# A change to a kernel

A Trainium2 kernel in Tile for eight cores. Each change is traced through the code before it is run; then its result is given, and at the end why.

## The inputs

From the reference program:

~~~python
kernel_name = 'mk_prb_d1_jaxref_r8_6be1d0'
_drawn_inputs = setup_float32
def setup_float32(seed: int=0):
    np.random.seed(seed)
    _w = jnp.asarray
    def _L0_attn_setup():
        import jax, jax.numpy as jnp
        import numpy as np
        import math
        HIDDEN = 128
        HEADS = 16
        HEAD_DIM = HIDDEN // HEADS
        B, S = (2, 256)
        def _xavier(key, shape):
            fan_in, fan_out = (shape[1], shape[0])
            limit = math.sqrt(6.0 / (fan_in + fan_out))
            return jax.random.uniform(key, shape, jnp.float32, -limit, limit)
        key = jax.random.key(0)
        ks = jax.random.split(key, 5)
        x = jax.random.normal(ks[0], (B, S, HIDDEN), jnp.float32)
        Wq = _xavier(ks[1], (HIDDEN, HIDDEN))
        Wk = _xavier(ks[2], (HIDDEN, HIDDEN))
        Wv = _xavier(ks[3], (HIDDEN, HIDDEN))
        Wo = _xavier(ks[4], (HIDDEN, HIDDEN))
        bq = jnp.zeros((HIDDEN,), jnp.float32)
        bk = jnp.zeros((HIDDEN,), jnp.float32)
        bv = jnp.zeros((HIDDEN,), jnp.float32)
        bo = jnp.zeros((HIDDEN,), jnp.float32)
        return {'x': x, 'Wq': Wq, 'bq': bq, 'Wk': Wk, 'bk': bk, 'Wv': Wv, 'bv': bv, 'Wo': Wo, 'bo': bo}
    _L0_attn_in = _L0_attn_setup()
    def _L0_ffn_setup():
        import jax, jax.numpy as jnp
        import numpy as np
        key = jax.random.key(0)
        k1, k2, k3 = jax.random.split(key, 3)
        B, T, D, E = (4, 256, 128, 8)
        x = jax.random.normal(k1, (B, T, D), dtype=jnp.float32)
        gate_w = jax.random.normal(k2, (E, D), dtype=jnp.float32) * (1.0 / np.sqrt(D))
        bound = float(np.sqrt(6.0 / (D + D)))
        We = jax.random.uniform(k3, (E, D, D), dtype=jnp.float32, minval=-bound, maxval=bound)
        return {'x': x, 'gate_w': gate_w, 'We': We}
    _L0_ffn_in = _L0_ffn_setup()
    _d = {'L0_attn_x': _L0_attn_in['x'], 'L0_attn_Wq': _L0_attn_in['Wq'], 'L0_attn_bq': _L0_attn_in['bq'], 'L0_attn_Wk': _L0_attn_in['Wk'], 'L0_attn_bk': _L0_attn_in['bk'], 'L0_attn_Wv': _L0_attn_in['Wv'], 'L0_attn_bv': _L0_attn_in['bv'], 'L0_attn_Wo': _L0_attn_in['Wo'], 'L0_attn_bo': _L0_attn_in['bo'], 'L0_ffn_gate_w': _L0_ffn_in['gate_w'], 'L0_ffn_We': _L0_ffn_in['We']}
    _x0 = _d['L0_attn_x']
    _d['L0_attn_x'] = jax.random.normal(jax.random.fold_in(jax.random.key(0), 1), (32, 256, 128), dtype=_x0.dtype)
    del _x0
    return _d
def setup_float32(seed=0):
    import zlib
    import numpy as np
    out = dict(_drawn_inputs(seed))
    spreads = {'L0_attn_bq': (0.0, 0.582),
     'L0_attn_bk': (0.0, 0.8),
     'L0_attn_bv': (0.0, 0.1),
     'L0_attn_bo': (0.0, 0.1)}
    factors = {}
    for name, (base, spread) in spreads.items():
        noise = np.random.default_rng([zlib.crc32(name.encode()), seed]).standard_normal(out[name].shape)
        drawn = base * np.exp(spread * noise) if base else spread * noise
        out[name] = jnp.asarray(drawn.astype(out[name].dtype))
    for name, factor in factors.items():
        out[name] = (out[name] * factor).astype(out[name].dtype)
    return out
def setup_inputs():
    return {k: jnp.asarray(v).astype(jnp.bfloat16) for k, v in setup_float32(0).items()}
~~~

## The kernel

This version passes the check below.

~~~python
import numpy as np
import ml_dtypes
from concourse import mybir
import concourse.bass as bass
from concourse.libnrt import (
    PhysicalAddress,
    get_dma_mask_from_physical,
    logical_to_physical_core_id,
)
BF = mybir.dt.bfloat16
F32 = mybir.dt.float32
AF = mybir.ActivationFunctionType
OP = mybir.AluOpType
AX = mybir.AxisListType
NEG = -1e30
def input_shard_spec():
    return {"L0_attn_x": (("core_a", "core_b", "hbm"), None, None)}
def bc(ap, axis, n):
    ap = ap.unsqueeze(axis)
    shape = list(ap.shape)
    shape[axis] = n
    return ap.to_broadcast(shape)
def constants():
    p = np.arange(128)
    ident = np.eye(128)
    r = p % 32
    col = np.arange(128)
    maskl = (r[:, None] == (col % 32)[None, :]).astype(np.float64)
    nat = 2 * (r % 16) + r // 16
    maskr = np.where(nat[:, None] > nat[None, 0:32], NEG, 0.0)
    ones_bd = (p[:, None] // 32 == np.arange(32)[None, :] // 8).astype(np.float64)
    kmask = ((p[:, None] % 32) // 8 == np.arange(4)[None, :]).astype(np.float64)
    vmask = (p[:, None] // 32 == np.arange(4)[None, :]).astype(np.float64)
    selbo = np.zeros((128, 128))
    selbo[11, :] = 1.0
    ones = np.ones((128, 128))
    parts = dict(ident=ident, maskl=maskl, maskr=maskr, ones_bd=ones_bd, kmask=kmask,
                 vmask=vmask, selbo=selbo, ones=ones)
    off, o = {}, 0
    for k, v in parts.items():
        off[k] = (o, o + v.shape[1])
        o += v.shape[1]
    blob = np.concatenate(list(parts.values()), axis=1).astype(ml_dtypes.bfloat16)
    return blob, off
FILLS = [[0, 1], [2, 3, 4], [5, 6, 7]]
def kernel(tc, ins, outs):
    nc = tc.nc
    x = ins["L0_attn_x"]
    out = outs[0]
    blob, off = constants()
    blob_d = nc.inline_tensor(blob.view(np.uint8), name="cblob").bitcast(BF)
    NB = blob.shape[1]
    scale = float(1.0 / np.sqrt(8.0))
    nc.scalar.preload_act_table_set("natural_log_exp_and_others")
    wscr = nc.dram_tensor("wscr", [64, 128], BF)
    with tc.sbuf_pool(name="sb", bufs=1) as sb, tc.sbuf_pool(name="eb", bufs=4) as eb, \
            tc.psum_pool(name="ps", bufs=1) as ps:
        def T(shape, dt, name):
            return sb.tile(shape, dt, name=name)
        xt = T([128, 4, 2, 128], BF, "xt")
        cb = T([128, NB], BF, "cb")
        rows = T([12, 128], BF, "rows")
        w4 = T([128, 4, 128], BF, "w4")
        we = T([128, 8, 128], BF, "we")
        C = {k: cb[:, a:b] for k, (a, b) in off.items()}
        for b in range(4):
            nc.sync.dma_start(out=xt[:, b].rearrange("p t d -> p (t d)"),
                              in_=x[b].rearrange("(p t) d -> p (t d)", t=2))
        nc.scalar.dma_start(out=cb[:], in_=blob_d[:, :])
        for i, n in enumerate(["Wq", "Wk", "Wv", "Wo"]):
            nc.sync.dma_start(out=w4[:, i], in_=ins["L0_attn_" + n][:, :])
        nc.gpsimd.dma_start(out=rows[0:8, :], in_=ins["L0_ffn_gate_w"][:, :])
        for i, n in enumerate(["bq", "bk", "bv", "bo"]):
            nc.gpsimd.dma_start(out=rows[8 + i:9 + i, :], in_=ins["L0_attn_" + n][:].unsqueeze(0))
        nc.sync.dma_start(out=we[:], in_=ins["L0_ffn_We"][:, :, :].rearrange("e d m -> d e m"))
        S = [ps.tile([128, 2, 512], F32, name=f"S{i}") for i in range(2)]
        AV = ps.tile([128, 512], F32, name="AV")
        PT = ps.tile([128, 8, 128], BF, name="PT")
        QK = ps.tile([128, 512], F32, name="QK")
        FV = ps.tile([128, 512], F32, name="FV")
        stats = T([128, 8, 6], F32, "stats")
        mv = T([128, 8, 2], F32, "mv")
        lnv = T([128, 8], F32, "lnv")
        rstd = T([128, 8], F32, "rstd")
        epsc = T([128, 1], F32, "epsc")
        nc.vector.memset(epsc[:], 1e-5)
        xn = T([128, 8, 128], BF, "xn")
        xT = T([128, 8, 128], BF, "xT")
        xnT = T([128, 4, 8, 2, 16], BF, "xnT")
        wT = T([128, 4, 128], BF, "wT")
        gT = T([128, 8], BF, "gT")
        bT = T([128, 4], F32, "bT")
        bqs = T([128, 1], F32, "bqs")
        bvb = T([128, 128], BF, "bvb")
        QT = T([128, 4, 256], BF, "QT")
        KT = T([128, 4, 8, 32], BF, "KT")
        Kz = T([128, 4, 8, 4, 32], BF, "Kz")
        Vc = T([128, 4, 32, 8], BF, "Vc")
        Vx = T([128, 4, 32, 4, 8], BF, "Vx")
        attnT = T([128, 4, 256], BF, "attnT")
        rec = T([128, 256], F32, "rec")
        xc = T([128, 4, 256], F32, "xc")
        cbc = T([128, 128], F32, "cbc")
        wbt = T([128, 8, 8, 128], BF, "wbt")
        xs = T([128, 8, 8, 128], BF, "xs")
        yo = T([128, 4, 256], BF, "yo")
        recv = T([128, 8, 4, 256], BF, "recv")
        mm = nc.tensor.matmul
        def ln(b):
            for t in range(2):
                i = 2 * b + t
                nc.vector.bn_stats(stats[:, i], xt[:, b, t])
                nc.vector.bn_aggr(mv[:, i], stats[:, i])
            s = slice(2 * b, 2 * b + 2)
            nc.scalar.activation(lnv[:, s], mv[:, s, 1], AF.Ln, bias=epsc[:], scale=1.0)
            nc.scalar.activation(rstd[:, s], lnv[:, s], AF.Exp, scale=-0.5)
            for t in range(2):
                i = 2 * b + t
                nc.vector.tensor_scalar(xn[:, i], xt[:, b, t], mv[:, i, 0:1], rstd[:, i:i + 1],
                                        OP.subtract, OP.mult)
        def xTrans(b):
            for t in range(2):
                nc.tensor.transpose(PT[:, t], xt[:, b, t], C["ident"])
            nc.scalar.activation(xT[:, 2 * b:2 * b + 2], PT[:, 0:2], AF.Copy)
        def xnTrans(b):
            for t in range(2):
                nc.tensor.transpose(PT[:, 4 + t], xn[:, 2 * b + t], C["ident"])
            nc.vector.tensor_copy(xnT[:, b].rearrange("d k t p -> d t k p"),
                                  PT[:, 4:6].rearrange("d t (k p) -> d t k p", p=16))
        def weights():
            nc.tensor.transpose(PT[:, 7, 0:12], rows[:], C["ident"][0:12, 0:12])
            nc.vector.tensor_copy(gT[:], PT[:, 7, 0:8])
            nc.vector.tensor_copy(bT[:], PT[:, 7, 8:12])
            nc.vector.tensor_scalar(bqs[:], bT[:, 0:1], scale, None, OP.mult)
            qkb = QK[:].bitcast(BF).rearrange("p (a b) -> p a b", b=128)
            for i in range(4):
                nc.tensor.transpose(qkb[:, i], w4[:, i], C["ident"])
            nc.vector.tensor_copy(wT[:], qkb[:, 0:4])
        def qkv(b):
            r = xnT[:, b].rearrange("d k t p -> d (k t p)")
            mm(QK[:, 0:256], lhsT=wT[:, 0], rhs=r, start=True, stop=True)
            mm(QK[:, 256:512], lhsT=wT[:, 1], rhs=r, start=True, stop=True)
            nc.scalar.activation(QT[:, b], QK[:, 0:256], AF.Identity, bias=bqs[:], scale=scale)
            nc.vector.tensor_scalar(KT[:, b].rearrange("d k p -> d (k p)"), QK[:, 256:512],
                                    bT[:, 1:2], None, OP.add)
            nc.vector.tensor_tensor(Kz[:, b], bc(KT[:, b], 2, 4),
                                    bc(bc(C["kmask"], 1, 8), 3, 32), OP.mult)
            wv = wT[:, 2].rearrange("d (s j e) -> d j s e", s=4, j=4)
            for kb in range(8):
                l = xnT[:, b, kb].rearrange("d t p -> d (t p)")
                for j in range(4):
                    mm(FV[32 * j:32 * j + 32, 32 * kb:32 * kb + 32], lhsT=l, rhs=wv[:, j],
                       start=(kb == 0), stop=(kb == 7), skip_group_check=True)
            nc.vector.tensor_copy(Vc[:, b].rearrange("p a e -> p (a e)"), FV[:, 0:256])
            nc.gpsimd.tensor_tensor(Vx[:, b], bc(Vc[:, b], 2, 4),
                                    bc(bc(C["vmask"], 1, 32), 3, 8), OP.mult)
        def gates():
            for i in range(8):
                mm(AV[:, 8 * i:8 * i + 8], lhsT=xT[:, i], rhs=gT[:], start=(i == 0), stop=(i == 7),
                   skip_group_check=True)
            mm(AV[:, 64:72], lhsT=C["ones"], rhs=gT[:], start=False, stop=True, skip_group_check=True)
            z0 = T([128, 8, 8], F32, "z0")
            G = T([128, 8], F32, "G")
            nc.vector.tensor_copy(z0[:], AV[:, 0:64])
            nc.vector.tensor_copy(G[:], AV[:, 64:72])
            mg = T([128, 8, 8], F32, "mg")
            v1 = T([128, 8], F32, "v1")
            v2 = T([128, 8], F32, "v2")
            eq = T([128, 8, 8], F32, "eq")
            z2 = T([128, 8, 8], F32, "z2")
            sel = T([128, 8, 8], F32, "sel")
            ez = T([128, 8, 8], F32, "ez")
            sm = T([128, 8], F32, "sm")
            rs = T([128, 8], F32, "rs")
            wb = T([128, 8, 8], BF, "wb")
            V = nc.vector
            V.tensor_tensor(mg[:], bc(mv[:, :, 0], 2, 8), bc(G[:], 1, 8), OP.mult)
            V.tensor_tensor(z0[:], z0[:], mg[:], OP.subtract)
            V.tensor_reduce(v1[:], z0[:], AX.X, OP.max)
            V.tensor_tensor(z0[:], z0[:], bc(v1[:], 2, 8), OP.subtract)
            V.tensor_scalar(eq[:], z0[:], 0.0, -3e38, OP.is_ge, OP.mult)
            V.tensor_tensor(z2[:], z0[:], eq[:], OP.add)
            V.tensor_reduce(v2[:], z2[:], AX.X, OP.max)
            V.tensor_tensor(sel[:], z0[:], bc(v2[:], 2, 8), OP.is_ge)
            V.tensor_tensor(z0[:], z0[:], bc(rstd[:], 2, 8), OP.mult)
            nc.scalar.activation(ez[:], z0[:], AF.Exp)
            V.tensor_tensor(ez[:], ez[:], sel[:], OP.mult)
            V.tensor_reduce(sm[:], ez[:], AX.X, OP.add)
            V.reciprocal(rs[:], sm[:])
            V.tensor_tensor(wb[:], ez[:], bc(rs[:], 2, 8), OP.mult)
            nc.tensor.transpose(PT[0:64, 6], wb[:].rearrange("p a e -> p (a e)"), C["ident"])
            wts = T([64, 128], BF, "wts")
            V.tensor_copy(wts[:], PT[0:64, 6])
            nc.sync.dma_start(out=wscr[:, :], in_=wts[:])
            for h in range(2):
                nc.sync.dma_start(
                    out=wbt[:, 4 * h:4 * h + 4].rearrange("p a e q -> p (a e q)"),
                    in_=wscr[32 * h:32 * h + 32, :].rearrange("a q -> (a q)").partition_broadcast(128))
        def xscale(b):
            for i in (2 * b, 2 * b + 1):
                nc.vector.tensor_tensor(xs[:, i].rearrange("d e (k p) -> d e k p", p=16),
                                        bc(xnT[:, i // 2, :, i % 2], 1, 8),
                                        wbt[:, i].rearrange("d e (k p) -> d e k p", p=16), OP.mult)
        def resid():
            nc.vector.tensor_copy(bvb[:], bT[:, 2:3].to_broadcast([128, 128]))
            mm(FV[:, 256:384], lhsT=bvb[:], rhs=wT[:, 3], start=True, stop=False)
            mm(FV[:, 256:384], lhsT=C["selbo"][0:12, :], rhs=rows[:], start=False, stop=True)
            nc.vector.tensor_copy(cbc[:], FV[:, 256:384])
            for b in range(4):
                nc.gpsimd.tensor_tensor(xc[:, b].rearrange("p (t d) -> p t d", t=2), xt[:, b],
                                        bc(cbc[:], 1, 2), OP.add)
        fill_no = [0]
        def fill(b, f, pr):
            st = S[fill_no[0] % 2]
            fill_no[0] += 1
            o = 0
            for n, kb in enumerate(FILLS[f]):
                W = 256 - 32 * kb
                for i in range(2):
                    s = 2 * pr + i
                    R = slice(32 * s, 32 * s + 32)
                    mm(st[:, i, o:o + W], lhsT=Kz[R, b, kb].rearrange("p j k -> p (j k)"),
                       rhs=QT[R, b, 32 * kb:256], start=(n == 0), stop=False, skip_group_check=True)
                for i in range(2):
                    s = 2 * pr + i
                    R = slice(32 * s, 32 * s + 32)
                    mm(st[:, i, o:o + 32], lhsT=C["maskl"][R, :], rhs=C["maskr"][R, :],
                       start=False, stop=True, skip_group_check=True)
                o += W
            e = eb.tile([128, 2, 480], BF, name="e")
            nc.scalar.activation(e[:, :, 0:o], st[:, :, 0:o], AF.Exp)
            return e
        def av(b, f, pr, e):
            o = 0
            for kb in FILLS[f]:
                W = 256 - 32 * kb
                for i in range(2):
                    s = 2 * pr + i
                    R = slice(32 * s, 32 * s + 32)
                    mm(AV[R, 32 * kb:256],
                       lhsT=Vx[:, b, 4 * kb + s].rearrange("p j e -> p (j e)"), rhs=e[:, i, o:o + W],
                       start=(kb == 0), stop=False, skip_group_check=True)
                for i in range(2):
                    s = 2 * pr + i
                    R = slice(32 * s, 32 * s + 32)
                    mm(AV[R, 256 + 32 * kb:512],
                       lhsT=C["ones_bd"], rhs=e[:, i, o:o + W],
                       start=False, stop=(kb == 7), skip_group_check=True)
                o += W
        def norm(b):
            nc.vector.reciprocal(rec[:], AV[:, 256:512])
            nc.vector.tensor_tensor(attnT[:, b].rearrange("d (t k p) -> d k t p", t=2, p=16),
                                    AV[:, 0:256].rearrange("d (k t p) -> d k t p", t=2, p=16),
                                    rec[:].rearrange("d (k t p) -> d k t p", t=2, p=16), OP.mult)
        def ffn(b):
            for t in range(2):
                i = 2 * b + t
                o = FV[:, 256 + 128 * t:384 + 128 * t]
                for e in range(8):
                    mm(o, lhsT=xs[:, i, e], rhs=we[:, e], start=(t == 0 and e == 0), stop=False,
                       skip_group_check=True)
        def wo(b):
            for t in range(2):
                o = FV[:, 256 + 128 * t:384 + 128 * t]
                mm(o, lhsT=attnT[:, b, 128 * t:128 * t + 128], rhs=wT[:, 3],
                   start=False, stop=True, skip_group_check=True)
            nc.vector.tensor_tensor(yo[:, b], FV[:, 256:512], xc[:, b], OP.add)
        with tc.collective(replica_groups=[list(range(8))], shared_outs=[recv[:]], sems=4) as cc:
            ln(0)
            xTrans(0)
            weights()
            xnTrans(0)
            qkv(0)
            for b in range(1, 4):
                ln(b)
                xTrans(b)
            gates()
            resid()
            for b in range(4):
                prev = None
                if b < 3:
                    xnTrans(b + 1)
                for f in range(3):
                    for pr in range(2):
                        e = fill(b, f, pr)
                        if prev:
                            av(*prev)
                        prev = (b, f, pr, e)
                if b < 3:
                    qkv(b + 1)
                av(*prev)
                norm(b)
                xscale(b)
                ffn(b)
                wo(b)
            ov = out[:, :, :].rearrange("(r b) (p t) d -> p r b (t d)", b=4, t=2)
            for arm in tc.SwitchCoreId([mybir.EngineType.Pool, mybir.EngineType.SP], n=256):
                rank = arm.logical % 8
                me = logical_to_physical_core_id(arm.logical, arm.node_id_4)
                base = arm.logical - rank
                root = logical_to_physical_core_id(base, arm.node_id_4)
                pa = PhysicalAddress.from_phys(root, node_id=arm.node_id_4)
                if rank == 0:
                    masks = [get_dma_mask_from_physical(
                        logical_to_physical_core_id(base + r, arm.node_id_4), root) for r in range(1, 8)]
                    total = sum(bin(m).count("1") for m in masks)
                    cc.wait_entry_barrier(synchronizes=[recv[:]])
                    for b in range(4):
                        nc.sync.dma_start(out=ov[:, 0, b], in_=yo[:, b])
                        cc.wait_inc(cc.sems[b], total, acquire=[recv[:, 1:8, b]])
                        nc.sync.dma_start(out=ov[:, 1:8, b], in_=recv[:, 1:8, b])
                else:
                    mask = get_dma_mask_from_physical(me, root)
                    for b in range(4):
                        cc.remote_dma(recv[:, rank, b], yo[:, b], remote_sem=cc.sems[b], pid=pa.pnc,
                                      routing_id=pa.rid, dma_engine_mask=mask)
~~~

## The check

Each version is built for the chip and then run in the instruction-level simulator with its race detector on. The run must end, and the outputs must be finite and agree with the reference within bounds. A version can fail by a data race, a semaphore race, a deadlock, NaN or inf, wrong values, a read of memory that it has not written, or a refusal by the build. The simulator fills memory that was never written with NaN and refuses most reads of bytes that still belong to an earlier tile. Tile gives a tile its slot at its first write; tiles of one tag take their slots in the order in which the code first writes them, while other ready work may be reordered; a deadlock over slots is found when the kernel is built.

## Change 1, to the kernel above

~~~diff
--- before.py
+++ after.py
@@ -28,13 +28,12 @@
     maskl = (r[:, None] == (col % 32)[None, :]).astype(np.float64)
     nat = 2 * (r % 16) + r // 16
     maskr = np.where(nat[:, None] > nat[None, 0:32], NEG, 0.0)
-    ones_bd = (p[:, None] // 32 == np.arange(32)[None, :] // 8).astype(np.float64)
-    kmask = ((p[:, None] % 32) // 8 == np.arange(4)[None, :]).astype(np.float64)
+    kmask = ((p[:, None] % 32) // 8 == np.arange(128)[None, :] // 32).astype(np.float64)
     vmask = (p[:, None] // 32 == np.arange(4)[None, :]).astype(np.float64)
     selbo = np.zeros((128, 128))
-    selbo[11, :] = 1.0
+    selbo[9, :] = 1.0
     ones = np.ones((128, 128))
-    parts = dict(ident=ident, maskl=maskl, maskr=maskr, ones_bd=ones_bd, kmask=kmask,
+    parts = dict(ident=ident, maskl=maskl, maskr=maskr, kmask=kmask,
                  vmask=vmask, selbo=selbo, ones=ones)
     off, o = {}, 0
     for k, v in parts.items():
@@ -42,7 +41,8 @@
         o += v.shape[1]
     blob = np.concatenate(list(parts.values()), axis=1).astype(ml_dtypes.bfloat16)
     return blob, off
-FILLS = [[0, 1], [2, 3, 4], [5, 6, 7]]
+CHUNKS = [[0, 4], [1, 3], [2, 5, 6, 7]]
+PIECES = {0: [(0, 128)], 1: [(32, 32), (64, 64)], 2: [(64, 64)], 3: [(96, 32)]}
 def kernel(tc, ins, outs):
     nc = tc.nc
     x = ins["L0_attn_x"]
@@ -59,25 +59,37 @@
             return sb.tile(shape, dt, name=name)
         xt = T([128, 4, 2, 128], BF, "xt")
         cb = T([128, NB], BF, "cb")
-        rows = T([12, 128], BF, "rows")
+        rows = T([10, 128], BF, "rows")
         w4 = T([128, 4, 128], BF, "w4")
         we = T([128, 8, 128], BF, "we")
         C = {k: cb[:, a:b] for k, (a, b) in off.items()}
-        for b in range(4):
-            nc.sync.dma_start(out=xt[:, b].rearrange("p t d -> p (t d)"),
-                              in_=x[b].rearrange("(p t) d -> p (t d)", t=2))
-        nc.scalar.dma_start(out=cb[:], in_=blob_d[:, :])
-        for i, n in enumerate(["Wq", "Wk", "Wv", "Wo"]):
+        rowsA = T([2, 128], BF, "rowsA")
+        def xload(b0, b1):
+            nc.sync.dma_start(out=xt[:, b0:b1].rearrange("p b t d -> p b (t d)"),
+                              in_=x[b0:b1].rearrange("b (p t) d -> p b (t d)", t=2))
+        def wload(i, n):
             nc.sync.dma_start(out=w4[:, i], in_=ins["L0_attn_" + n][:, :])
+        xload(0, 1)
+        nc.sync.dma_start(out=cb[:], in_=blob_d[:, :])
+        wload(0, "Wq")
+        wload(1, "Wk")
+        for i, n in enumerate(["bq", "bk"]):
+            nc.sync.dma_start(out=rowsA[i:i + 1, :], in_=ins["L0_attn_" + n][:].unsqueeze(0))
+        xload(1, 4)
         nc.gpsimd.dma_start(out=rows[0:8, :], in_=ins["L0_ffn_gate_w"][:, :])
-        for i, n in enumerate(["bq", "bk", "bv", "bo"]):
+        for i, n in enumerate(["bv", "bo"]):
             nc.gpsimd.dma_start(out=rows[8 + i:9 + i, :], in_=ins["L0_attn_" + n][:].unsqueeze(0))
+        wload(2, "Wv")
+        wload(3, "Wo")
         nc.sync.dma_start(out=we[:], in_=ins["L0_ffn_We"][:, :, :].rearrange("e d m -> d e m"))
-        S = [ps.tile([128, 2, 512], F32, name=f"S{i}") for i in range(2)]
-        AV = ps.tile([128, 512], F32, name="AV")
-        PT = ps.tile([128, 8, 128], BF, name="PT")
-        QK = ps.tile([128, 512], F32, name="QK")
+        SA = ps.tile([128, 3, 512], F32, name="SA")
+        SB = ps.tile([128, 2, 512], F32, name="SB")
+        AV = ps.tile([128, 2, 4, 4, 9], F32, name="AV")
+        MI = ps.tile([128, 512], F32, name="MI")
         FV = ps.tile([128, 512], F32, name="FV")
+        MIb = MI[:].bitcast(BF).rearrange("p (a b) -> p a b", b=128)
+        FVb = FV[:].bitcast(BF).rearrange("p (a b) -> p a b", b=128)
+        SBb = SB[:].rearrange("p a b -> p (a b)").bitcast(BF).rearrange("p (a b) -> p a b", b=128)
         stats = T([128, 8, 6], F32, "stats")
         mv = T([128, 8, 2], F32, "mv")
         lnv = T([128, 8], F32, "lnv")
@@ -94,11 +106,13 @@
         bvb = T([128, 128], BF, "bvb")
         QT = T([128, 4, 256], BF, "QT")
         KT = T([128, 4, 8, 32], BF, "KT")
-        Kz = T([128, 4, 8, 4, 32], BF, "Kz")
-        Vc = T([128, 4, 32, 8], BF, "Vc")
-        Vx = T([128, 4, 32, 4, 8], BF, "Vx")
+        Kz = T([128, 4, 8, 128], BF, "Kz")
+        Vc = T([128, 4, 32, 9], BF, "Vc")
+        Vx = T([128, 4, 32, 4, 9], BF, "Vx")
+        vm = T([128, 4], F32, "vm")
+        at = T([128, 4, 2, 128], BF, "at")
         attnT = T([128, 4, 256], BF, "attnT")
-        rec = T([128, 256], F32, "rec")
+        rec = T([128, 4, 2, 16], F32, "rec")
         xc = T([128, 4, 256], F32, "xc")
         cbc = T([128, 128], F32, "cbc")
         wbt = T([128, 8, 8, 128], BF, "wbt")
@@ -120,49 +134,58 @@
                                         OP.subtract, OP.mult)
         def xTrans(b):
             for t in range(2):
-                nc.tensor.transpose(PT[:, t], xt[:, b, t], C["ident"])
-            nc.scalar.activation(xT[:, 2 * b:2 * b + 2], PT[:, 0:2], AF.Copy)
+                nc.tensor.transpose(FVb[:, t], xt[:, b, t], C["ident"])
+            nc.scalar.activation(xT[:, 2 * b:2 * b + 2], FVb[:, 0:2], AF.Copy)
         def xnTrans(b):
             for t in range(2):
-                nc.tensor.transpose(PT[:, 4 + t], xn[:, 2 * b + t], C["ident"])
+                nc.tensor.transpose(MIb[:, t], xn[:, 2 * b + t], C["ident"])
             nc.vector.tensor_copy(xnT[:, b].rearrange("d k t p -> d t k p"),
-                                  PT[:, 4:6].rearrange("d t (k p) -> d t k p", p=16))
-        def weights():
-            nc.tensor.transpose(PT[:, 7, 0:12], rows[:], C["ident"][0:12, 0:12])
-            nc.vector.tensor_copy(gT[:], PT[:, 7, 0:8])
-            nc.vector.tensor_copy(bT[:], PT[:, 7, 8:12])
+                                  MIb[:, 0:2].rearrange("d t (k p) -> d t k p", p=16))
+        def wqk():
+            for i in range(2):
+                nc.tensor.transpose(SBb[:, i], w4[:, i], C["ident"])
+            nc.scalar.activation(wT[:, 0:2], SBb[:, 0:2], AF.Copy)
+            nc.tensor.transpose(SBb[:, 8, 0:2], rowsA[:], C["ident"][0:2, 0:2])
+            nc.vector.tensor_copy(bT[:, 0:2], SBb[:, 8, 0:2])
             nc.vector.tensor_scalar(bqs[:], bT[:, 0:1], scale, None, OP.mult)
-            qkb = QK[:].bitcast(BF).rearrange("p (a b) -> p a b", b=128)
-            for i in range(4):
-                nc.tensor.transpose(qkb[:, i], w4[:, i], C["ident"])
-            nc.vector.tensor_copy(wT[:], qkb[:, 0:4])
-        def qkv(b):
+        def wvo():
+            for i in range(2, 4):
+                nc.tensor.transpose(SBb[:, i], w4[:, i], C["ident"])
+            nc.scalar.activation(wT[:, 2:4], SBb[:, 2:4], AF.Copy)
+            nc.gpsimd.memset(Vc[:, :, :, 8:9], 1.0)
+            nc.vector.tensor_copy(vm[:], C["vmask"])
+        def wgate():
+            nc.tensor.transpose(FVb[:, 7, 0:10], rows[:], C["ident"][0:10, 0:10])
+            nc.vector.tensor_copy(gT[:], FVb[:, 7, 0:8])
+            nc.vector.tensor_copy(bT[:, 2:4], FVb[:, 7, 8:10])
+        def qk(b):
             r = xnT[:, b].rearrange("d k t p -> d (k t p)")
-            mm(QK[:, 0:256], lhsT=wT[:, 0], rhs=r, start=True, stop=True)
-            mm(QK[:, 256:512], lhsT=wT[:, 1], rhs=r, start=True, stop=True)
-            nc.scalar.activation(QT[:, b], QK[:, 0:256], AF.Identity, bias=bqs[:], scale=scale)
-            nc.vector.tensor_scalar(KT[:, b].rearrange("d k p -> d (k p)"), QK[:, 256:512],
+            mm(MI[:, 0:256], lhsT=wT[:, 0], rhs=r, start=True, stop=True)
+            mm(MI[:, 256:512], lhsT=wT[:, 1], rhs=r, start=True, stop=True)
+            nc.vector.tensor_scalar(KT[:, b].rearrange("d k p -> d (k p)"), MI[:, 256:512],
                                     bT[:, 1:2], None, OP.add)
-            nc.vector.tensor_tensor(Kz[:, b], bc(KT[:, b], 2, 4),
-                                    bc(bc(C["kmask"], 1, 8), 3, 32), OP.mult)
+            nc.scalar.activation(QT[:, b], MI[:, 0:256], AF.Identity, bias=bqs[:], scale=scale)
+            nc.vector.tensor_tensor(Kz[:, b].rearrange("p k (j c) -> p k j c", j=4), bc(KT[:, b], 2, 4),
+                                    bc(C["kmask"].rearrange("p (j c) -> p j c", j=4), 1, 8), OP.mult)
+        def vproj(b):
             wv = wT[:, 2].rearrange("d (s j e) -> d j s e", s=4, j=4)
             for kb in range(8):
                 l = xnT[:, b, kb].rearrange("d t p -> d (t p)")
                 for j in range(4):
-                    mm(FV[32 * j:32 * j + 32, 32 * kb:32 * kb + 32], lhsT=l, rhs=wv[:, j],
+                    mm(MI[32 * j:32 * j + 32, 32 * kb:32 * kb + 32], lhsT=l, rhs=wv[:, j],
                        start=(kb == 0), stop=(kb == 7), skip_group_check=True)
-            nc.vector.tensor_copy(Vc[:, b].rearrange("p a e -> p (a e)"), FV[:, 0:256])
-            nc.gpsimd.tensor_tensor(Vx[:, b], bc(Vc[:, b], 2, 4),
-                                    bc(bc(C["vmask"], 1, 32), 3, 8), OP.mult)
+            nc.vector.tensor_copy(Vc[:, b, :, 0:8], MI[:, 0:256].rearrange("p (a e) -> p a e", e=8))
+            for j in range(4):
+                nc.gpsimd.tensor_scalar(Vx[:, b, :, j], Vc[:, b], vm[:, j:j + 1], 1.0, OP.mult, OP.mult)
         def gates():
             for i in range(8):
-                mm(AV[:, 8 * i:8 * i + 8], lhsT=xT[:, i], rhs=gT[:], start=(i == 0), stop=(i == 7),
+                mm(FV[:, 128 + 8 * i:136 + 8 * i], lhsT=xT[:, i], rhs=gT[:], start=(i == 0), stop=(i == 7),
                    skip_group_check=True)
-            mm(AV[:, 64:72], lhsT=C["ones"], rhs=gT[:], start=False, stop=True, skip_group_check=True)
+            mm(FV[:, 192:200], lhsT=C["ones"], rhs=gT[:], start=False, stop=True, skip_group_check=True)
             z0 = T([128, 8, 8], F32, "z0")
             G = T([128, 8], F32, "G")
-            nc.vector.tensor_copy(z0[:], AV[:, 0:64])
-            nc.vector.tensor_copy(G[:], AV[:, 64:72])
+            nc.vector.tensor_copy(z0[:], FV[:, 128:192])
+            nc.vector.tensor_copy(G[:], FV[:, 192:200])
             mg = T([128, 8, 8], F32, "mg")
             v1 = T([128, 8], F32, "v1")
             v2 = T([128, 8], F32, "v2")
@@ -188,70 +211,76 @@
             V.tensor_reduce(sm[:], ez[:], AX.X, OP.add)
             V.reciprocal(rs[:], sm[:])
             V.tensor_tensor(wb[:], ez[:], bc(rs[:], 2, 8), OP.mult)
-            nc.tensor.transpose(PT[0:64, 6], wb[:].rearrange("p a e -> p (a e)"), C["ident"])
+            nc.tensor.transpose(FVb[0:64, 6], wb[:].rearrange("p a e -> p (a e)"), C["ident"])
             wts = T([64, 128], BF, "wts")
-            V.tensor_copy(wts[:], PT[0:64, 6])
+            V.tensor_copy(wts[:], FVb[0:64, 6])
             nc.sync.dma_start(out=wscr[:, :], in_=wts[:])
-            for h in range(2):
+            for h in range(4):
                 nc.sync.dma_start(
-                    out=wbt[:, 4 * h:4 * h + 4].rearrange("p a e q -> p (a e q)"),
-                    in_=wscr[32 * h:32 * h + 32, :].rearrange("a q -> (a q)").partition_broadcast(128))
+                    out=wbt[:, 2 * h:2 * h + 2].rearrange("p a e q -> p (a e q)"),
+                    in_=wscr[16 * h:16 * h + 16, :].rearrange("a q -> (a q)").partition_broadcast(128))
         def xscale(b):
             for i in (2 * b, 2 * b + 1):
-                nc.vector.tensor_tensor(xs[:, i].rearrange("d e (k p) -> d e k p", p=16),
+                eng = nc.vector if i % 4 != 3 else nc.gpsimd
+                eng.tensor_tensor(xs[:, i].rearrange("d e (k p) -> d e k p", p=16),
                                         bc(xnT[:, i // 2, :, i % 2], 1, 8),
                                         wbt[:, i].rearrange("d e (k p) -> d e k p", p=16), OP.mult)
         def resid():
             nc.vector.tensor_copy(bvb[:], bT[:, 2:3].to_broadcast([128, 128]))
             mm(FV[:, 256:384], lhsT=bvb[:], rhs=wT[:, 3], start=True, stop=False)
-            mm(FV[:, 256:384], lhsT=C["selbo"][0:12, :], rhs=rows[:], start=False, stop=True)
+            mm(FV[:, 256:384], lhsT=C["selbo"][0:10, :], rhs=rows[:], start=False, stop=True)
             nc.vector.tensor_copy(cbc[:], FV[:, 256:384])
             for b in range(4):
                 nc.gpsimd.tensor_tensor(xc[:, b].rearrange("p (t d) -> p t d", t=2), xt[:, b],
                                         bc(cbc[:], 1, 2), OP.add)
-        fill_no = [0]
-        def fill(b, f, pr):
-            st = S[fill_no[0] % 2]
-            fill_no[0] += 1
+        def fill(g, chunks):
+            st = (SA, SB)[g % 2]
+            m = len(chunks)
+            os_ = [0] * m
+            depth = max(len(CHUNKS[c]) for (_, c, _) in chunks)
+            for n in range(depth):
+                for i, (b, c, s) in enumerate(chunks):
+                    if n >= len(CHUNKS[c]):
+                        continue
+                    kb = CHUNKS[c][n]
+                    W = 256 - 32 * kb
+                    R = slice(32 * s, 32 * s + 32)
+                    mm(st[:, i, os_[i]:os_[i] + W], lhsT=Kz[R, b, kb], rhs=QT[R, b, 32 * kb:256],
+                       start=(n == 0), stop=False, skip_group_check=True)
+                for i, (b, c, s) in enumerate(chunks):
+                    if n >= len(CHUNKS[c]):
+                        continue
+                    R = slice(32 * s, 32 * s + 32)
+                    mm(st[:, i, os_[i]:os_[i] + 32], lhsT=C["maskl"][R, :], rhs=C["maskr"][R, :],
+                       start=False, stop=True, skip_group_check=True)
+                    os_[i] += 256 - 32 * CHUNKS[c][n]
+            e = eb.tile([128, 3, 384], BF, name="e")
+            nc.scalar.activation(e[:, 0:m], st[:, 0:m, 0:384], AF.Exp)
+            return e
+        def av(chunk, ei):
+            b, c, s = chunk
             o = 0
-            for n, kb in enumerate(FILLS[f]):
-                W = 256 - 32 * kb
-                for i in range(2):
-                    s = 2 * pr + i
-                    R = slice(32 * s, 32 * s + 32)
-                    mm(st[:, i, o:o + W], lhsT=Kz[R, b, kb].rearrange("p j k -> p (j k)"),
-                       rhs=QT[R, b, 32 * kb:256], start=(n == 0), stop=False, skip_group_check=True)
-                for i in range(2):
-                    s = 2 * pr + i
-                    R = slice(32 * s, 32 * s + 32)
-                    mm(st[:, i, o:o + 32], lhsT=C["maskl"][R, :], rhs=C["maskr"][R, :],
-                       start=False, stop=True, skip_group_check=True)
-                o += W
-            e = eb.tile([128, 2, 480], BF, name="e")
-            nc.scalar.activation(e[:, :, 0:o], st[:, :, 0:o], AF.Exp)
-            return e
-        def av(b, f, pr, e):
-            o = 0
-            for kb in FILLS[f]:
-                W = 256 - 32 * kb
-                for i in range(2):
-                    s = 2 * pr + i
-                    R = slice(32 * s, 32 * s + 32)
-                    mm(AV[R, 32 * kb:256],
-                       lhsT=Vx[:, b, 4 * kb + s].rearrange("p j e -> p (j e)"), rhs=e[:, i, o:o + W],
-                       start=(kb == 0), stop=False, skip_group_check=True)
-                for i in range(2):
-                    s = 2 * pr + i
-                    R = slice(32 * s, 32 * s + 32)
-                    mm(AV[R, 256 + 32 * kb:512],
-                       lhsT=C["ones_bd"], rhs=e[:, i, o:o + W],
-                       start=False, stop=(kb == 7), skip_group_check=True)
-                o += W
+            for kb in CHUNKS[c]:
+                for t in range(2):
+                    m0 = max(0, kb - 4 * t)
+                    if m0 > 3:
+                        continue
+                    for p0, M in PIECES[m0]:
+                        q = o + 128 * t + p0 - 32 * kb
+                        mm(AV[p0:p0 + M, t, s], lhsT=ei[:, q:q + M], rhs=Vx[:, b, 4 * kb + s],
+                           start=(c == 0 and s == 0 and kb == 0 and t == 0), stop=False, skip_group_check=True)
+                o += 256 - 32 * kb
         def norm(b):
-            nc.vector.reciprocal(rec[:], AV[:, 256:512])
-            nc.vector.tensor_tensor(attnT[:, b].rearrange("d (t k p) -> d k t p", t=2, p=16),
-                                    AV[:, 0:256].rearrange("d (k t p) -> d k t p", t=2, p=16),
-                                    rec[:].rearrange("d (k t p) -> d k t p", t=2, p=16), OP.mult)
+            a = AV[:].rearrange("p t s j e -> p t (s j) e")
+            nc.vector.reciprocal(rec[:, b], a[:, :, :, 8])
+            for t in range(2):
+                nc.vector.tensor_tensor(at[:, b, t].rearrange("p (h e) -> p h e", e=8), a[:, t, :, 0:8],
+                                        bc(rec[:, b, t], 2, 8), OP.mult)
+        def attnt(b):
+            for t in range(2):
+                nc.tensor.transpose(FVb[:, t], at[:, b, t], C["ident"])
+            nc.vector.tensor_copy(attnT[:, b].rearrange("d (t k p) -> d k t p", t=2, p=16),
+                                  FVb[:, 0:2].rearrange("d a (k t p) -> d (a k) t p", t=2, p=16))
         def ffn(b):
             for t in range(2):
                 i = 2 * b + t
@@ -267,32 +296,54 @@
             nc.vector.tensor_tensor(yo[:, b], FV[:, 256:512], xc[:, b], OP.add)
         with tc.collective(replica_groups=[list(range(8))], shared_outs=[recv[:]], sems=4) as cc:
             ln(0)
+            wqk()
+            xnTrans(0)
+            qk(0)
+            wvo()
+            vproj(0)
             xTrans(0)
-            weights()
-            xnTrans(0)
-            qkv(0)
             for b in range(1, 4):
                 ln(b)
                 xTrans(b)
-            gates()
-            resid()
-            for b in range(4):
-                prev = None
-                if b < 3:
-                    xnTrans(b + 1)
-                for f in range(3):
-                    for pr in range(2):
-                        e = fill(b, f, pr)
-                        if prev:
-                            av(*prev)
-                        prev = (b, f, pr, e)
-                if b < 3:
-                    qkv(b + 1)
-                av(*prev)
-                norm(b)
-                xscale(b)
-                ffn(b)
-                wo(b)
+            stream = [(b, c, s) for b in range(4) for c in range(3) for s in range(4)]
+            fills, i = [], 0
+            while i < 48:
+                m = 3 if len(fills) % 2 == 0 else 2
+                fills.append(stream[i:i + m])
+                i += m
+            pend = []
+            left = [12] * 4
+            def drain(pend):
+                for ch, ei in pend:
+                    av(ch, ei)
+                    b = ch[0]
+                    left[b] -= 1
+                    if left[b] == 0:
+                        norm(b)
+                        ffn(b)
+                        attnt(b)
+                        wo(b)
+                        if b < 2:
+                            xscale(b + 2)
+            for g, ch in enumerate(fills):
+                e = fill(g, ch)
+                if any(c[1:] == (0, 0) for c in ch):
+                    b = ch[0][0]
+                    b = [c[0] for c in ch if c[1:] == (0, 0)][0]
+                    if b < 3:
+                        xnTrans(b + 1)
+                        qk(b + 1)
+                        vproj(b + 1)
+                drain(pend)
+                pend = [(c, e[:, i]) for i, c in enumerate(ch)]
+                if g == 0:
+                    wgate()
+                    gates()
+                    resid()
+                if g == 6:
+                    xscale(0)
+                    xscale(1)
+            drain(pend)
             ov = out[:, :, :].rearrange("(r b) (p t) d -> p r b (t d)", b=4, t=2)
             for arm in tc.SwitchCoreId([mybir.EngineType.Pool, mybir.EngineType.SP], n=256):
                 rank = arm.logical % 8
~~~

### Trace

1. The hunks, in order.
- Constants: `ones_bd` goes, `kmask` widens to 128 columns, and the `selbo` row moves from 11 to 9.
- `FILLS` becomes `CHUNKS` and `PIECES`.
- Loads: `rows` shrinks to [10,128], `rowsA` [2,128] is new, and the x loads are split 1+3.
- PSUM: SA (3 banks), SB (2), AV, MI and FV, with bf16 views `MIb`, `FVb` and `SBb`.
- SBUF: `Kz`, `Vc`, `Vx` and `rec` are reshaped; `vm` and `at` are new.
- The helpers `wqk`, `wvo`, `wgate`, `qk` and `vproj` replace `weights` and `qkv`. Gates move to FV.
- `xscale` may run on GpSimd, and `wbt` is loaded in four parts.
- `fill`, `av` and `norm` are rewritten; `attnt` is new.
- The main loop becomes a stream of 48 chunks in fills of 3 and 2, with `drain`, and `xscale(0)` and `xscale(1)` sit at `g == 6`.

2. Constants and rows. `rows` holds the gate in 0..7, bv in 8 and bo in 9, so `selbo[9, :]` selects bo. `bT[:, 2:4]` takes transposed columns 8:10, so bT[:,2] is bv. `rowsA` feeds bT[:,0:2]. `C["ones_bd"]` has no remaining user, since `av` was rewritten. `kmask` viewed as (j c) repeats the old mask 32 times along c. Consistent.

3. PSUM space. SA is 3·2 KiB and SB is 2·2 KiB. AV is 2·4·4·9 = 288 fp32 = 1152 B, so one bank. MI and FV take one each. The sum is 8 banks, exactly what a partition has.

4. Chunk widths. c=0 gives 256+128 = 384, c=1 gives 224+160 = 384, and c=2 gives 192+96+64+32 = 384. Each chunk has its own bank `st[:, i]` and one `s`, so one bank sees one row tile per fill. At n=0 `start` clears the bits, the mask adds, and n=1 lands on clear bits and overwrites. `os_[i]` advances after the mask. `e[:, 0:m]` is written and only i < m is read. Closed.

5. `av`. The first matmul for each b has c=0, s=0, kb=0, t=0 and piece (0,128), so its clear covers all four quadrants of AV's bank. For kb=1, t=0 the pieces are (32,32) and (64,64), with q = o+0 and o+32. For kb=4, t=1, q = o. For kb=7, t=1, m0=3 gives piece (96,32) with q = o+128+96-224 = o. The rhs is [128,4,9] and the output [M,4,9]. Every (t,s) is fully covered by kb=0, so `norm` reads nothing unwritten. Column 8 of `Vc` is 1.0, so it carries the row sum per head. Correct.

6. `norm` and `attnt` layout. `(s j)` merges strides 36 and 9, giving head 4s+j, which agrees with `(s j e)` of `wv`. `(a k)` merges strides 128 and 32, and `attnT` is then in t, k, p order as `wo` expects. The layout is right.

7. Producers of the stream's operands. Fill indices are g0: 0–2, g1: 3–4, g2: 5–7, g3: 8–9, g4: 10–12. Chunk (1,0,0) is index 12, in g4, and needs Kz and QT of b=1. `qk(1)` was traced at g=0. Index 24 is in g9 (23–24), after `qk(2)` at g=4; index 36 is in g14 (35–37), after `qk(3)` at g=9. For `Vx`, `vproj(b+1)` accompanies `qk(b+1)`. All are written before their reads.

8. Another moved producer is `xscale`, which alone writes `xs`. Is `xs` of batch 0 written before `ffn(0)` reads it? At iteration g the code runs `fill(g, ch)`, then `drain(pend)` with the chunks of g-1, and only at the end the `if g == 6:` block. `left[0]` starts at 12 and falls by one for each of chunks 0..11.
- At g=1, chunks 0–2 drain: left[0] = 9.
- At g=2, chunks 3–4: left[0] = 7.
- At g=3, chunks 5–7: left[0] = 4.
- At g=4, chunks 8–9: left[0] = 2.
- At g=5, chunks 10, 11 and 12 drain: after 11, left[0] = 0.

So at g=5 the code runs `norm(0)` and `ffn(0)`.

9. `ffn(0)` issues `mm(o, lhsT=xs[:, i, e], ...)` for i = 0, 1. `xscale(0)` first appears in the code at the end of g=6, one iteration later. Within `drain`, `xscale(b + 2)` for b=0 comes after `wo(0)` and writes i = 4, 5 only. Could any earlier line write xs[:,0] or xs[:,1]? The declaration `xs = T([128, 8, 8, 128], BF, "xs")` writes nothing, `gates` at g=0 ends with `wbt`, and there is no memset of `xs`. Tile derives dependencies from the traced order, so the later `xscale(0)` becomes a write after the read, not a producer of it. The 16 matmuls of `ffn(0)` therefore read bytes that nothing has written.

10. The later batches. Chunk 23 is in g9 and drains at g=10, so `ffn(1)` follows `xscale(1)` of g=6. `ffn(2)` and `ffn(3)` follow the `xscale` calls of `wo(0)` and `wo(1)`. Only batch 0 is hit.

11. The order `ffn(b)`, `attnt(b)`, `wo(b)` in FV. `ffn` opens sums in FV[:, 256:512] with `stop=False`. `attnt` transposes into `FVb[:, 0:2]`, which is fp32 columns 0..127 of the same bank. The Trainium skill's PSUM page states that a transpose of 2-byte elements clears the bank's written-bits whatever its flag. Then `wo`, with `start=False`, would overwrite the expert sums instead of adding to them whenever the transposes run after `ffn` in PE order. That is a second fault, giving finite wrong values for batches whose `xs` is valid.

12. Gates in FV. Columns 128..199 open with one `start`, and the others land on clear bits. `wgate` uses columns 448..511, and the `wb` transpose uses 384..447 after the copies out. Nothing accumulates across them. GpSimd takes i = 3 and 7 in `xscale`, with all operands in SBUF; the `Vx` products are SBUF only too. Legal.

13. Weighing. The read in step 9 is certain from Python order alone, on every schedule, and is reached at the first batch's `ffn`. The lost expert sum of step 11 would appear only at `wo(0)`, afterwards. The unwritten bytes of `xs` are the first expected failure: the simulator holds NaN there, or the read of a tile before its first write is refused. It should be reported as a read of memory never written rather than as a later NaN.

Verdict before the run: it reads memory that it has not written, or goes out of bounds (chance of passing: 2 in 100).

### Result

The version read memory that it had not written, or went out of bounds.

~~~text
concourse.bass_interp.WorkerFailure: Worker process crashed during simulation: 1 (exit code 1), 2 (exit code 1), 3 (exit code 1), 4 (exit code 1), 5 (exit code 1), 6 (exit code 1), 7 (exit code 1), 8 (exit code 1)
Worker 1 raised RuntimeError: Attempt to read data for sbuf tensor xs_154 (id: 37) accessed memory that's uninitialized
(The other workers' errors are in this exception's `raised`, and on stderr.)
~~~

## Trying a fix

Step 9 found it: the uninitialized read of `xs_154` is `ffn(0)` at g=5, ahead of `xscale(0)` under `if g == 6:`. The producer must be traced by g=4. Step 11's cleared sums, the second fault, need `attnt(b)` ahead of `ffn(b)`.

~~~diff
--- before.py
+++ after.py
@@ -321,6 +321,6 @@
                     if left[b] == 0:
                         norm(b)
+                        attnt(b)
                         ffn(b)
-                        attnt(b)
                         wo(b)
                         if b < 2:
@@ -341,5 +341,5 @@
                     gates()
                     resid()
-                if g == 6:
+                if g == 4:
                     xscale(0)
                     xscale(1)
~~~

At the end of g=4, `wbt` and `xnT` of batches 0 and 1 are already written, so `xs` gets its values before the drain of g=5. With `attnt` first, its copy leaves FV before `ffn` opens the sums, and `wo` adds to set bits. No tile or space is added. The remaining risk is a slip in the rewritten attention that the crash hid; its indices agree when recounted, so a pass is likely. Chance of passing: 87 in 100.

The patched version passed the check.

The run confirms both edits together, though not on a chip; neither hunk was tested alone. The patch cures the fault and keeps the change, but `ffn(b)` now has to wait for the copy in `attnt(b)`, and so for `norm(b)`. Transposing into `MIb` would let `ffn(b)` stay ahead of `attnt(b)`. "The producer must be traced by g=4" is too strict: g=5 before `drain(pend)` would also do.

## Why change 1 failed

The deciding rule is Tile's: dependencies come from the traced order, so a later writer must wait for the earlier reader instead of feeding it. Before the change, `xscale(b)` stood just ahead of `ffn(b)`, and no transpose used FV's bank.

A chip would multiply whatever SBUF held into batch 0's expert sum; that sum, or its loss by the fault of step 11, would leave the output wrong there too (not run).

The trace in hindsight. Steps 8 and 9 decided it, and they hold. The result settles the doubt of step 9 whether anything earlier wrote `xs`. It does not test step 11, because the run stopped before that could show. The Trainium skill's PSUM page supports the loss; no run isolates it.

To carry over. When a software-pipelined loop moves a producer to a fixed trip, count at which trip the delayed consumer first runs for each batch, the first one above all. When a 2-byte transpose moves into a bank with an open sum, check that it does not fall between that sum's matmuls.
